# Layer 0, row 0: second output block moved from fp32 products to hi/lo split float32r products, with the start-up order on PE, ScalarE, VectorE and GpSimd adjusted

A Trainium2 kernel in raw Bass, reviewed for correctness before it was run.

## The reference

~~~python
import numpy as np
import jax
import jax.numpy as jnp
def _softmax(x, axis=-1):
    return jax.nn.softmax(x, axis=axis)
def _gelu(x):
    return jax.nn.gelu(x, approximate=True)
def _silu(x):
    return jax.nn.silu(x)
def _sigmoid(x):
    return jax.nn.sigmoid(x)
def _layernorm(x, axis=-1, eps=1e-05):
    m = jnp.mean(x, axis=axis, keepdims=True)
    v = jnp.var(x, axis=axis, keepdims=True)
    return (x - m) / jnp.sqrt(v + eps)
def _scatter_add(tgt, idx, src, axis=0):
    return tgt.at[idx].add(src)
def _segment_sum(src, seg, n):
    return jax.ops.segment_sum(src, seg, n)
kernel_name = 'mk_cond_resid_d4_seqx_r4_8db887'
def setup_inputs(seed: int=0):
    np.random.seed(seed)
    _w = jnp.asarray
    def _rec_inputs():
        import jax
        import jax.numpy as jnp
        _rk = jax.random.key(seed)
        x = 7.22e-05 + 1 * jax.random.normal(jax.random.fold_in(_rk, 1), (4, 512, 256), jnp.float32)
        _lenS = 512 - jax.random.randint(jax.random.fold_in(_rk, 7), (4,), 0, max(1, 512 // 4) + 1, jnp.int32)
        _lenS2 = 512 - jax.random.randint(jax.random.fold_in(_rk, 8), (4,), 0, max(1, 512 // 4) + 1, jnp.int32)
        cond_8 = jax.random.uniform(jax.random.fold_in(_rk, 11), (4, 8), jnp.float32, 0.0, 0.999837)
        return (x, cond_8)
    x, cond_8 = _rec_inputs()
    def _L0_cond_setup():
        import jax, jax.numpy as jnp
        import numpy as np
        key = jax.random.key(seed)
        k1, k2, k3, k4, k5 = jax.random.split(key, 5)
        B, N, T, O, G = (32, 64, 256, 256, 8)
        x = jax.random.normal(k1, (B, N, T), dtype=jnp.float32)
        y = jax.random.uniform(k2, (B, G), dtype=jnp.float32)
        weight = jax.random.normal(k3, (G, O, T), dtype=jnp.float32) * (1.0 / np.sqrt(T))
        mask = jax.random.uniform(k4, (O, T), dtype=jnp.float32)
        bias = jax.random.normal(k5, (O,), dtype=jnp.float32)
        return {'x': x, 'y': y, 'weight': weight, 'mask': mask, 'bias': bias}
    _L0_cond_all = _L0_cond_setup()
    _L0_cond_in = {k: v for k, v in _L0_cond_all.items() if k in ('weight', 'mask', 'bias')}
    del _L0_cond_all
    def _L1_cond_setup():
        import jax, jax.numpy as jnp
        import numpy as np
        B, S, D = (16, 512, 256)
        E, H = (8, 512)
        key = jax.random.key(seed)
        ks = jax.random.split(key, 8)
        scale = 0.02
        x = jax.random.normal(ks[0], (B, S, D), dtype=jnp.float32)
        opcode_onehot = jax.random.uniform(ks[1], (B, E), dtype=jnp.float32)
        W_up = jax.random.normal(ks[2], (E, H, D), dtype=jnp.float32) * scale
        b_up = jnp.zeros((E, H), dtype=jnp.float32)
        W_gate = jax.random.normal(ks[3], (E, H, D), dtype=jnp.float32) * scale
        b_gate = jnp.zeros((E, H), dtype=jnp.float32)
        W_down = jax.random.normal(ks[4], (E, D, H), dtype=jnp.float32) * scale
        b_down = jnp.zeros((E, D), dtype=jnp.float32)
        return {'x': x, 'opcode_onehot': opcode_onehot, 'W_up': W_up, 'b_up': b_up, 'W_gate': W_gate, 'b_gate': b_gate, 'W_down': W_down, 'b_down': b_down}
    _L1_cond_all = _L1_cond_setup()
    _L1_cond_in = {k: v for k, v in _L1_cond_all.items() if k in ('W_up', 'b_up', 'W_gate', 'b_gate', 'W_down', 'b_down')}
    del _L1_cond_all
    def _L2_cond_setup():
        import jax, jax.numpy as jnp
        import numpy as np
        TOP_K = 2
        NUM_MOE_LAYERS = 12
        def _gemma_mlp(x, gate_w, up_w, down_w):
            g = jnp.einsum('bsh,hi->bsi', x, gate_w)
            u = jnp.einsum('bsh,hi->bsi', x, up_w)
            return jnp.einsum('bsi,ih->bsh', jax.nn.gelu(g, approximate=True) * u, down_w)
        key = jax.random.key(seed)
        ks = jax.random.split(key, 8)
        B, S, H, I, E = (32, 64, 256, 1024, 8)
        std = 0.02
        return {'x': jax.random.normal(ks[0], (B, S, H), jnp.float32), 'router_logits': jax.random.normal(ks[1], (B, E), jnp.float32), 'skill_gate': jax.random.normal(ks[2], (E, H, I), jnp.float32) * std, 'skill_up': jax.random.normal(ks[3], (E, H, I), jnp.float32) * std, 'skill_down': jax.random.normal(ks[4], (E, I, H), jnp.float32) * std, 'shared_gate': jax.random.normal(ks[5], (H, I), jnp.float32) * std, 'shared_up': jax.random.normal(ks[6], (H, I), jnp.float32) * std, 'shared_down': jax.random.normal(ks[7], (I, H), jnp.float32) * std}
    _L2_cond_all = _L2_cond_setup()
    _L2_cond_in = {k: v for k, v in _L2_cond_all.items() if k in ('skill_gate', 'skill_up', 'skill_down', 'shared_gate', 'shared_up', 'shared_down')}
    del _L2_cond_all
    def _L3_cond_setup():
        import jax, jax.numpy as jnp
        import numpy as np
        R = 16
        ALPHA = 32.0
        SCALING = ALPHA / R
        key = jax.random.key(seed)
        ks = jax.random.split(key, 6)
        B, T, C, O, E = (16, 375, 256, 256, 8)
        x = jax.random.normal(ks[0], (B, T, C), dtype=jnp.float32)
        w = jax.random.uniform(ks[1], (B, E), dtype=jnp.float32)
        W_base = jax.random.normal(ks[2], (O, C), dtype=jnp.float32) * 0.02
        b_base = jax.random.normal(ks[3], (O,), dtype=jnp.float32) * 0.02
        As = jax.random.normal(ks[4], (E, R, C), dtype=jnp.float32) * 0.02
        Bs = jax.random.normal(ks[5], (E, O, R), dtype=jnp.float32) * 0.02
        return {'x': x, 'w': w, 'W_base': W_base, 'b_base': b_base, 'As': As, 'Bs': Bs}
    _L3_cond_all = _L3_cond_setup()
    _L3_cond_in = {k: v for k, v in _L3_cond_all.items() if k in ('W_base', 'b_base', 'As', 'Bs')}
    del _L3_cond_all
    return {'x': x, 'cond_8': cond_8, 'L0_cond_weight': _L0_cond_in['weight'], 'L0_cond_mask': _L0_cond_in['mask'], 'L0_cond_bias': _L0_cond_in['bias'], 'L1_cond_W_up': _L1_cond_in['W_up'], 'L1_cond_b_up': _L1_cond_in['b_up'], 'L1_cond_W_gate': _L1_cond_in['W_gate'], 'L1_cond_b_gate': _L1_cond_in['b_gate'], 'L1_cond_W_down': _L1_cond_in['W_down'], 'L1_cond_b_down': _L1_cond_in['b_down'], 'L2_cond_skill_gate': _L2_cond_in['skill_gate'], 'L2_cond_skill_up': _L2_cond_in['skill_up'], 'L2_cond_skill_down': _L2_cond_in['skill_down'], 'L2_cond_shared_gate': _L2_cond_in['shared_gate'], 'L2_cond_shared_up': _L2_cond_in['shared_up'], 'L2_cond_shared_down': _L2_cond_in['shared_down'], 'L3_cond_W_base': _L3_cond_in['W_base'], 'L3_cond_b_base': _L3_cond_in['b_base'], 'L3_cond_As': _L3_cond_in['As'], 'L3_cond_Bs': _L3_cond_in['Bs']}
def reference(x, cond_8, L0_cond_weight, L0_cond_mask, L0_cond_bias, L1_cond_W_up, L1_cond_b_up, L1_cond_W_gate, L1_cond_b_gate, L1_cond_W_down, L1_cond_b_down, L2_cond_skill_gate, L2_cond_skill_up, L2_cond_skill_down, L2_cond_shared_gate, L2_cond_shared_up, L2_cond_shared_down, L3_cond_W_base, L3_cond_b_base, L3_cond_As, L3_cond_Bs):
    import jax
    import jax.numpy as jnp
    def _L0_cond_ref(x, y, weight, mask, bias):
        import jax, jax.numpy as jnp
        import numpy as np
        masked_w = weight * mask[None, :, :]
        w_bot = jnp.einsum('bg,got->bot', y, masked_w)
        return jnp.einsum('bnt,bot->bno', x, w_bot) + bias
    def _L1_cond_ref(x, opcode_onehot, W_up, b_up, W_gate, b_gate, W_down, b_down):
        import jax, jax.numpy as jnp
        import numpy as np
        B, S, D = (16, 512, 256)
        E, H = (8, 512)
        expert = jnp.argmax(opcode_onehot, axis=-1)
        wu, bu = (W_up[expert], b_up[expert])
        wg, bg = (W_gate[expert], b_gate[expert])
        wd, bd = (W_down[expert], b_down[expert])
        up = jnp.einsum('bsd,bhd->bsh', x, wu) + bu[:, None, :]
        gate = jnp.einsum('bsd,bhd->bsh', x, wg) + bg[:, None, :]
        hidden = jax.nn.silu(up) * gate
        out = jnp.einsum('bsh,bdh->bsd', hidden, wd) + bd[:, None, :]
        return out
    def _L2_cond_ref(x, router_logits, skill_gate, skill_up, skill_down, shared_gate, shared_up, shared_down):
        import jax, jax.numpy as jnp
        import numpy as np
        TOP_K = 2
        NUM_MOE_LAYERS = 12
        def _gemma_mlp(x, gate_w, up_w, down_w):
            g = jnp.einsum('bsh,hi->bsi', x, gate_w)
            u = jnp.einsum('bsh,hi->bsi', x, up_w)
            return jnp.einsum('bsi,ih->bsh', jax.nn.gelu(g, approximate=True) * u, down_w)
        B = x.shape[0]
        E = skill_gate.shape[0]
        rw = jax.nn.softmax(router_logits.astype(jnp.float32), axis=-1)
        w, sel = jax.lax.top_k(rw, TOP_K)
        w = w / w.sum(axis=-1, keepdims=True)
        w = w.astype(x.dtype)
        scale = 1.0 / NUM_MOE_LAYERS
        w = scale * w + (1.0 - scale) * jax.lax.stop_gradient(w)
        dense_w = jnp.zeros((B, E), x.dtype).at[jnp.arange(B)[:, None], sel].add(w)
        def step(acc, params):
            g, u, d, we = params
            return (acc + we[:, None, None] * _gemma_mlp(x, g, u, d), None)
        out, _ = jax.lax.scan(step, jnp.zeros_like(x), (skill_gate, skill_up, skill_down, dense_w.T))
        out = out + _gemma_mlp(x, shared_gate, shared_up, shared_down)
        return out
    def _L3_cond_ref(x, w, W_base, b_base, As, Bs):
        import jax, jax.numpy as jnp
        import numpy as np
        R = 16
        ALPHA = 32.0
        SCALING = ALPHA / R
        out = jnp.einsum('btc,oc->bto', x, W_base) + b_base
        h = jnp.einsum('btc,erc->bter', x, As)
        lora = jnp.einsum('bter,eor,be->bto', h, Bs, w)
        return out + lora * SCALING
    x = x + _L0_cond_ref(x, cond_8, L0_cond_weight, L0_cond_mask, L0_cond_bias)
    x = x + _L1_cond_ref(x, cond_8, L1_cond_W_up, L1_cond_b_up, L1_cond_W_gate, L1_cond_b_gate, L1_cond_W_down, L1_cond_b_down)
    x = x + _L2_cond_ref(x, cond_8, L2_cond_skill_gate, L2_cond_skill_up, L2_cond_skill_down, L2_cond_shared_gate, L2_cond_shared_up, L2_cond_shared_down)
    x = x + _L3_cond_ref(x, cond_8, L3_cond_W_base, L3_cond_b_base, L3_cond_As, L3_cond_Bs)
    return x
_drawn_inputs = setup_inputs
def setup_inputs(seed=0):
    import zlib
    import numpy as np
    out = dict(_drawn_inputs(seed))
    spreads = {'L1_cond_b_up': (0.0, 0.8), 'L1_cond_b_gate': (0.0, 0.8), 'L1_cond_b_down': (0.0, 0.1)}
    factors = {'L3_cond_b_base': 5.68}
    for name, (base, spread) in spreads.items():
        noise = np.random.default_rng([zlib.crc32(name.encode()), seed]).standard_normal(out[name].shape)
        drawn = base * np.exp(spread * noise) if base else spread * noise
        out[name] = jnp.asarray(drawn.astype(out[name].dtype))
    for name, factor in factors.items():
        out[name] = (out[name] * factor).astype(out[name].dtype)
    return out
~~~

## The kernel before

This version passed the check below.

Parts that the change does not touch are left out, as marked.

~~~python
from contextlib import ExitStack
import numpy as np
import concourse.bass as bass
from concourse import mybir
F32 = mybir.dt.float32
F32R = mybir.dt.float32r
U32 = mybir.dt.uint32
BF16 = mybir.dt.bfloat16
ALU = mybir.AluOpType
ACT = mybir.ActivationFunctionType
AX = mybir.AxisListType
P = 128
B, T, D = 4, 512, 256
E = 8
CB = D // P
H1, H2 = 512, 1024
TILES1, TILES2 = H1 // P, H2 // P
UNITS2 = 3
WT = 3 * D
DOWN0 = 2 * D
GROUP = 4
QUAD = P // GROUP
HALVES = E // GROUP
FORE = 2 * P
RAW = 8
SPLIT = 4
AHEAD = 2
RANK = 16
LORA_SCALE = 32.0 / RANK
MOE_SCALE = 1.0 / 12
WARMUP = 18
PAD = 64
C_COND, C_REP, C_B0, C_B3, C_SEL, NCOLS = 0, 32, 36, 38, 40, 64
BU, BG, BD, NB1 = 0, TILES1, 2 * TILES1, 2 * TILES1 + CB
BLOCKS = [(1, 0, 0), (2, 0, 0), (2, 0, 1)]
# ... lines 36 to 38 left out
SIZE = [TILES1 if layer == 1 else TILES2 for layer, _, _ in BLOCKS]
FIRST = [sum(SIZE[:k]) for k in range(len(BLOCKS))]
NT = sum(SIZE)
TILES = [(n, k, i, *BLOCKS[k]) for k in range(len(BLOCKS)) for i, n in enumerate(range(FIRST[k], FIRST[k] + SIZE[k]))]
def block_at(layer, row, unit=0):
    return BLOCKS.index((layer, row, unit))
def build(nc, x_d, w0r_d, w0_d, mask_d, w1_d, b1_d, w2_d, base_d, lora_a_d, lora_b_d, out_d):
    ctx = ExitStack()
    with ctx:
        def sb(name, shape, dt=F32):
            return ctx.enter_context(nc.sbuf_tensor(name, shape, dt))
        def psum(name, shape):
            return ctx.enter_context(nc.psum_tensor(name, shape, F32))
        def sem(name):
            return ctx.enter_context(nc.semaphore(name))
# ... lines 54 to 102 left out
        lin_ps = psum("lin_ps", [P, 2, T])
        acc_ps = psum("acc_ps", [P, CB, T])
        aux_ps = psum("aux_ps", [P, CB, T])
        x0_in = [sem(f"x0_in{c}") for c in range(CB)]
        x_in = [sem(f"x_in{b}") for b in range(B)]
        w0r_in = [sem(f"w0r_in{q}") for q in range(CB * GROUP)]
        w0_in = [sem(f"w0_in{m}") for m in range(CB)]
        mask_in = [sem(f"mask_in{m}") for m in range(CB)]
        fore_in = [sem(f"fore_in{n}") for n in range(2)]
        b1_in = [sem(f"b1_in{b}") for b in range(B)]
# ... lines 113 to 120 left out
        ident_ready = sem("ident_ready")
        zeros_ready = sem("zeros_ready")
        primed_ready = sem("primed_ready")
        rep32_ready = sem("rep32_ready")
        sel_ready = sem("sel_ready")
        w0_row0_done = sem("w0_row0_done")
        w0_step = sem("w0_step")
        w0_masked_ready = sem("w0_masked_ready")
        w0_hi_ready = sem("w0_hi_ready")
        w0_lo_ready = sem("w0_lo_ready")
        l0_done = sem("l0_done")
        l0_added = sem("l0_added")
        l0_half_done = sem("l0_half_done")
        l0_half_added = sem("l0_half_added")
        x1_half_hi = sem("x1_half_hi")
        x_hi_ready = [sem(f"x_hi_ready{layer}") for layer in range(4)]
        x_lo_ready = [sem(f"x_lo_ready{layer}") for layer in range(4)]
        w_hi_ready = sem("w_hi_ready")
        w_hi_c0_ready = sem("w_hi_c0_ready")
        w_lo_ready = sem("w_lo_ready")
        w_lo_c0_ready = sem("w_lo_c0_ready")
        act_done = sem("act_done")
        lin_done = sem("lin_done")
        act_ready = sem("act_ready")
        hid_ready = sem("hid_ready")
# ... lines 146 to 162 left out
        l3_added = sem("l3_added")
        x_flat = x[:, :, :, :].rearrange("p b c t -> p (b c t)")
        cols = cols_w0[:, 0:NCOLS]
        w0 = cols_w0[:, NCOLS:NCOLS + CB * E * D].rearrange("p (m e d) -> p m e d", m=CB, e=E)
        w0r = cols_w0[:, NCOLS:NCOLS + CB * E * D].rearrange("p (m g h q d) -> p m g h q d", m=CB, g=2, h=HALVES, q=2)
        def x_part(t, b, c):
            return t[:, (b * CB + c) * T:(b * CB + c + 1) * T]
        def x_row(t, b):
            return t[:, b * CB * T:(b + 1) * CB * T]
        lora_bw = w3[:, :, 0:D]
        def w0_half(t, m):
            return t[:, m * CB * P:(m + 1) * CB * P]
        def cond(b, e):
            return cols[:, C_COND + b * E + e:C_COND + b * E + e + 1]
        def lora_bank(g):
            return [aux_ps[:, 0, :], aux_ps[:, 1, :], act_ps[:, 1, :], lin_ps[:, 1, :]][g]
        def l0_row0_half(m, half):
            return aux_ps[:, m, 0:T // 2] if half == 0 else acc_ps[:, m, T // 2:T]
        def l3_bank(b, m, t):
            if b < B - 1:
                return aux_ps[:, m, :]
            return [act_ps[:, 0, :], lin_ps[:, 0, :] if t == 0 else act_ps[:, 1, :]][m]
        L3_PIECES = [(b, m, 0, T) for b in range(B) for m in range(CB)][:-1] + [
            (B - 1, CB - 1, 0, T // 2), (B - 1, CB - 1, T // 2, T // 2)]
        def load_mask(queue, m):
            queue.dma_start(w0_half(mask[:, :], m), mask_d[:, m * D:(m + 1) * D]).then_inc(mask_in[m], 16)
        def load_x0(queue, c):
            queue.dma_start(x0[:, c, :], x_d[0, :, c * T:(c + 1) * T]).then_inc(x0_in[c], 16)
        def load_w0r(queue, q):
            a = NCOLS + q * 2 * D if q else 0
# ... lines 193 to 196 left out
        def _(sp):
# ... lines 198 to 225 left out
            for n, k, i, layer, b, u in TILES[2:]:
# ... lines 227 to 240 left out
                if n in (5, 10, 14):
                    r = {5: 1, 10: 2, 14: 3}[n]
                    sp.dma_start(x_row(x_flat, r), x_d[r, :, 0:CB * T]).then_inc(x_in[r], 16)
                if n == 4:
                    sp.wait_ge(w0_row0_done, CB)
                    for m in range(CB):
                        a = NCOLS + m * E * D
# ... lines 248 to 255 left out
        def _(pe):
            def product(out, hi, lo, cols_of, mov_hi, mov_lo, first, last, done=None, before=None, lo_ready=None):
                n = len(cols_of)
                for q, c in enumerate(cols_of):
# ... lines 260 to 270 left out
                if done is not None:
                    mm.then_inc(done, 1)
            def x_block(layer, b):
                def wait_hi(c):
                    pe.wait_ge(x_hi_ready[layer], (b - 1 if layer == 0 else b) * CB + c + 1)
                def wait_lo(c):
                    pe.wait_ge(x_lo_ready[layer], (b - 1 if layer == 0 else b) * CB + c + 1)
                return wait_hi, wait_lo
            def up_block(n, c, xh, xl):
                hi, lo = w_hi[:, n % SPLIT, :], w_lo[:, n % SPLIT, :]
# ... lines 281 to 288 left out
                product(lin_ps[:, n % 2, :], hi, lo, [(2 * c + 1) * P], xh[c:c + 1], xl[c:c + 1], c == 0, c == CB - 1,
                        lin_done if c == CB - 1 else None)
            def first_tile(n, c, kind):
                hi, lo = w_hi[:, n, :], w_lo[:, n, :]
                if kind == "hh":
                    pe.wait_ge(x_hi_ready[1], c + 1)
                    pe.wait_ge(w_hi_c0_ready if c == 0 else w_hi_ready, n + 1)
                if kind == "lh":
# ... lines 297 to 303 left out
                if last:
                    ins.then_inc(act_done, 1)
                ins = pe.matmul(lin_ps[:, n, :], w[:, (2 * c + 1) * P:(2 * c + 2) * P], mov, start=first, stop=last)
                if last:
                    ins.then_inc(lin_done, 1)
            def up(n, xh, xl, before=None):
                hi, lo = w_hi[:, n % SPLIT, :], w_lo[:, n % SPLIT, :]
# ... lines 311 to 320 left out
            def down(n):
# ... lines 322 to 325 left out
                for m in range(CB):
                    if n == 0:
                        pe.wait_ge(w0_masked_ready, m + 1)
                    if i == 0 and k >= 1:
                        pe.wait_ge(unit_added, (k - 1) * CB + m + 1)
                    product(acc_ps[:, m, :], hi, lo, [DOWN0 + m * P], [hid_hi[:, n % 2, :]], [hid_lo[:, n % 2, :]],
                            i == 0, i == SIZE[k] - 1,
                            down_done if m == CB - 1 else half_done if split_end else None)
            def x_parts(b, hi=x_hi, lo=x_lo):
                return [x_part(hi, b, c) for c in range(CB)], [x_part(lo, b, c) for c in range(CB)]
            def sum_row0(m, pieces):
                for g, h in pieces:
                    pe.wait_ge(w0r_in[(m * 2 + g) * HALVES + h], 16)
                    pe.wait_ge(sel_ready, h + 1)
                    for q in range(2):
                        a = (2 * g + q) * QUAD
                        mm = pe.matmul(acc_ps[a:a + QUAD, m, 0:D], sel[:, h, :], w0r[:, m, g, h, q, :], start=h == 0,
                                       stop=h == HALVES - 1)
                if pieces[-1] == (1, HALVES - 1):
                    mm.then_inc(w0_row0_done, 1)
            def layer0_row0(m):
                pe.wait_ge(w0_masked_ready, m + 1)
                for half in range(2):
                    for c in range(CB):
                        if m == 0 and half == 0:
                            pe.wait_ge(x0_in[c], 16)
                        ins = pe.matmul(l0_row0_half(m, half), w0_masked[:, (m * CB + c) * P:(m * CB + c + 1) * P],
                                        x0[:, c, half * T // 2:(half + 1) * T // 2], start=c == 0, stop=c == CB - 1)
                    ins.then_inc((l0_half_done, l0_done)[half], 1)
            def layer0(b, m):
                xh, xl = x_parts(b % 2, x0_hi, x0_lo)
                if b == 1:
                    pe.wait_ge(w3_lora_ready, m + 1)
                pe.wait_ge(l0_added, (b - 1) * CB + m + 1)
                if b >= 2:
                    pe.wait_ge(l3_added, (b - 2) * CB + m + 1)
                pe.wait_ge(w0_hi_ready, (b - 1) * CB + m + 1)
                pe.wait_ge(w0_lo_ready, (b - 1) * CB + m + 1)
                product(aux_ps[:, m, :], w0_hi[:, :], w0_lo[:, :], [(m * CB + c) * P for c in range(CB)],
                        xh, xl, True, True, l0_done, x_block(0, b) if m == 0 else None)
            def lora(g):
                pair, c = g // 2, g % 2
# ... lines 368 to 370 left out
                if g < 2:
                    pe.wait_ge(l0_added, g + 1)
                if g == 2:
                    pe.wait_ge(act_ready, TILES1)
# ... lines 375 to 381 left out
            def layer3(b, m):
                pe.wait_ge(w3_hi_ready, b + 1)
                pe.wait_ge(w3_lo_ready, b + 1)
                if b < B - 1:
                    pe.wait_ge(l0_added, (b + 2) * CB)
                xh, xl = x_parts(b)
                for _, _, t, count in [piece for piece in L3_PIECES if piece[:2] == (b, m)]:
# ... lines 389 to 391 left out
            def layer3_block(b, m, c):
                pe.wait_ge(w3_hi_ready, b + 1)
                pe.wait_ge(w3_lo_ready, b + 1)
                pe.wait_ge(l0_added, B * CB)
                for wait in x_block(3, b):
                    wait(c)
                product(l3_bank(b, m, 0), w3_hi[:, b, :], w3_lo[:, b, :], [c * D + m * P], [x_part(x_hi, b, c)],
                        [x_part(x_lo, b, c)], c == 0, c == CB - 1, l3_done if c == CB - 1 else None)
            pe.wait_ge(zeros_ready, 1)
            for _ in range(WARMUP):
                pe.matmul(aux_ps[:, 1, 0:2 * P], zeros[:, 0:P], zeros[:, :], start=True, stop=True)
            sum_row0(0, [(0, 0), (0, 1), (1, 0), (1, 1)])
            layer0_row0(0)
            sum_row0(1, [(0, 0), (1, 0), (0, 1), (1, 1)])
            first_tile(0, 0, "hh")
            layer0_row0(1)
            first_tile(0, 0, "lh")
            first_tile(1, 0, "hh")
            first_tile(1, 0, "lh")
            first_tile(0, 0, "hl")
            first_tile(1, 0, "hl")
            for kind in ("hh", "lh"):
                for n in range(2):
                    first_tile(n, 1, kind)
            for n in range(2):
                first_tile(n, 1, "hl")
            for n, k, i, layer, b, u in TILES[2:]:
                if n == TILES1:
                    for g in range(1, 2 * CB):
                        lora(g)
                    for c in range(CB):
                        for wait in x_block(layer, b):
                            wait(c)
                        up_block(n, c, *x_parts(b))
                else:
                    up(n, *x_parts(b), x_block(layer, b) if i == 0 else None)
                    if n < TILES1:
                        down(n - 2)
# ... lines 430 to 454 left out
        def _(act_e):
            def split_weights(n):
                act_e.wait_ge(raw_in[n % RAW], 16 * (n // RAW + 1))
                if n >= SPLIT:
                    act_e.wait_ge(down_done, n - (SPLIT - 1))
                act_e.activation(w_hi[:, n % SPLIT, :], raw[:, n % RAW, :], ACT.Copy).then_inc(w_hi_ready, 1)
            def split_first(n, part):
                a, z, landed, done = ((0, FORE, fore_in[n], w_hi_c0_ready), (FORE, WT, raw_in[n], w_hi_ready))[part]
                act_e.wait_ge(landed, 16)
                act_e.activation(w_hi[:, n, a:z], raw[:, n, a:z], ACT.Copy).then_inc(done, 1)
            def activate(n, func, bias):
                act_e.wait_ge(act_done, n + 1)
# ... lines 467 to 469 left out
            def split_hidden(n):
                act_e.wait_ge(hid_ready, n + 1)
                if n >= 2:
                    act_e.wait_ge(down_done, n - 1)
                act_e.activation(hid_hi[:, n % 2, :], hid[:, n % 2, :], ACT.Copy).then_inc(hid_hi_ready, 1)
            def split_w0(b, m):
                act_e.wait_ge(w0_masked_ready, b * CB + m + 1)
                act_e.wait_ge(l0_done, b * CB)
                act_e.activation(w0_half(w0_hi[:, :], m), w0_half(w0_masked[:, :], m), ACT.Copy).then_inc(w0_hi_ready, 1)
            def split_x0(b):
                act_e.wait_ge(x_in[b], 16)
                if b >= 2:
                    act_e.wait_ge(l0_done, (b - 1) * CB)
                for c in range(CB):
                    act_e.activation(x_part(x0_hi, b % 2, c), x_part(x_flat, b, c),
                                     ACT.Copy).then_inc(x_hi_ready[0], 1)
            def split_x(layer, b, c):
                if layer == 1:
                    act_e.wait_ge(l0_added, b * CB + c + 1)
                else:
                    act_e.wait_ge(unit_added, (block_at(1, b) if layer == 2 else block_at(2, b, 2)) * CB + c + 1)
                act_e.activation(x_part(x_hi, b, c), x_part(x_flat, b, c), ACT.Copy).then_inc(x_hi_ready[layer], 1)
            def split_lora_bw(pair):
                act_e.wait_ge(lora_bw_ready, 2 * pair + 2)
                act_e.activation(lora_bw_hi[:, 2 * pair:2 * pair + 2, :], lora_bw[:, 2 * pair:2 * pair + 2, :],
                                 ACT.Copy).then_inc(lora_bw_hi_ready, 1)
            def copy_lora(g):
                pair, c = g // 2, g % 2
                act_e.wait_ge(lora_done, g + 1)
                act_e.activation(w3[:, 2 * pair:2 * pair + 2, c * D:(c + 1) * D],
                                 lora_bank(g).rearrange("p (b d) -> p b d", b=2), ACT.Copy).then_inc(w3_lora_ready, 1)
            def split_w3(b):
                act_e.wait_ge(w3_ready, b + 1)
                act_e.activation(w3_hi[:, b, :], w3[:, b, :], ACT.Copy).then_inc(w3_hi_ready, 1)
            def func_of(k):
                return ACT.Silu if BLOCKS[k][0] == 1 else ACT.Gelu_apprx_tanh
            def prime(k):
                act_e.activation(primed[:, k:k + 1], zeros[:, k:k + 1], func_of(k)).then_inc(primed_ready, 1)
            def selectors():
                act_e.wait_ge(rep32_ready, 1)
                act_e.wait_ge(w0r_in[0], 16)
                for h in range(HALVES):
                    act_e.activation(sel[:, h, :], rep32[:, :], ACT.Copy,
                                     scale=cols[:, C_SEL + h:C_SEL + h + 1]).then_inc(sel_ready, 1)
            load_w0r(act_e, 1)
            load_w0r(act_e, 2)
            load_x0(act_e, 0)
            load_w0r(act_e, 4)
            act_e.wait_ge(zeros_ready, 1)
            act_e.activation(primed[:, len(BLOCKS):], zeros[:, 0:1], ACT.Exp).then_inc(primed_ready, 1)
            selectors()
            act_e.wait_ge(route, B + 1)
            act_e.activation(r_exp[:, :, :], r_low[:, :, :], ACT.Exp).then_inc(route_exp, 1)
            prime(0)
            for part in range(2):
                for n in range(2):
                    split_first(n, part)
            split_weights(2)
            for n, k, i, layer, b, u in TILES:
                if layer == 1 and i == 0:
                    act_e.wait_ge(b1_in[b], 16)
                activate(n, func_of(k), b1[:, b, BU + i:BU + i + 1] if layer == 1 else 0.0)
                if n == 0:
                    split_weights(n + 3)
                if n == TILES1 - 1:
                    split_weights(n + 1)
                if TILES1 <= n < NT - AHEAD:
# ... lines 537 to 540 left out
                if k >= 2 and i == 1 and BLOCKS[k - 1][0] == 1:
                    split_x(2, BLOCKS[k - 1][1], 0)
                if k >= 2 and i == 1 and BLOCKS[k - 1][0] == 2 and BLOCKS[k - 1][2] == 2:
                    split_x(3, BLOCKS[k - 1][1], 0)
                if k == 2 and i == 4:
                    split_x(1, 1, 0)
                if (layer, u, i) == (2, 1, 3) and 1 <= b < B - 1:
                    split_x(1, b + 1, 0)
                if (layer, b, u, i) == (2, 0, 2, 7) or (layer, u, i) == (2, 0, 6) and b >= 1:
                    split_w3(b)
# ... lines 551 to 556 left out
                if n == 1:
                    act_e.wait_ge(lora_a_in, 16)
                    act_e.activation(lora_a_hi[:, :], lora_a[:, :], ACT.Copy).then_inc(lora_a_hi_ready, 1)
                if n == TILES1 - 1:
                    prime(1)
# ... lines 562 to 583 left out
        def _(dve):
            step = [0]
            def routed(ins):
                step[0] += 1
                ins.then_inc(route, 1)
                dve.wait_ge(route, step[0])
            def row_cond(b):
# ... lines 591 to 599 left out
            def routing_low():
                routed(dve.tensor_tensor(r_low[:, :, :], r_top[:, :, :], r_top[:, :, 0:1].to_broadcast([P, B, E]),
                                         ALU.subtract))
            def routing_softmax():
                dve.wait_ge(route_exp, 1)
                routed(dve.tensor_reduce(r_sum[:, :], r_exp[:, :, :], AX.X, ALU.add))
                routed(dve.reciprocal(r_inv[:, :], r_sum[:, :]))
                routed(dve.tensor_tensor(r_prob[:, :, :], r_exp[:, :, 0:2], each(r_inv[:, :], 2), ALU.mult))
            def routing_total():
                routed(dve.memset(unit_w[:, :, :], 1.0))
                routed(dve.tensor_tensor(r_tot[:, :], r_prob[:, :, 0], r_prob[:, :, 1], ALU.add))
                routed(dve.reciprocal(r_inv[:, :], r_tot[:, :]))
            def routing_weight(q):
                routed(dve.tensor_tensor(r_w[:, :, q], r_prob[:, :, q], r_inv[:, :], ALU.mult))
                routed(dve.tensor_scalar(r_w12[:, :, q], r_w[:, :, q], MOE_SCALE, None, ALU.mult))
                routed(dve.scalar_tensor_tensor(out=unit_w[:, :, q], in0=r_w[:, :, q], scalar=1.0 - MOE_SCALE,
                                                in1=r_w12[:, :, q], op0=ALU.mult, op1=ALU.add))
            def by_block(t):
                return t.rearrange("p (m d) -> p m d", m=CB)
            def sum_w0(b, g):
                if b == 1:
                    if g == 0:
                        dve.wait_ge(w0_masked_ready, CB)
                        for m in range(CB):
                            dve.wait_ge(w0_in[m], 16)
                if g == 0:
                    if b >= 2:
                        dve.wait_ge(w0_masked_ready, b * CB)
                    ins = dve.tensor_scalar(by_block(w0_sum[:, :]), w0[:, :, g, :], cond(b, g), None, ALU.mult)
                else:
                    dve.wait_ge(w0_step, (b - 1) * E + g)
                    ins = dve.scalar_tensor_tensor(out=by_block(w0_sum[:, :]), in0=w0[:, :, g, :], scalar=cond(b, g),
                                                   in1=by_block(w0_sum[:, :]), op0=ALU.mult, op1=ALU.add)
                ins.then_inc(w0_step, 1)
            def mask_row0(m):
                dve.wait_ge(mask_in[m], 16)
                dve.wait_ge(w0_row0_done, m + 1)
                dve.tensor_tensor(w0_half(w0_masked[:, :], m), acc_ps[:, m, 0:D], w0_half(mask[:, :], m),
                                  ALU.mult).then_inc(w0_masked_ready, 1)
            def mask_w0(b):
                dve.wait_ge(w0_step, b * E)
                for m in range(CB):
                    dve.tensor_tensor(w0_half(w0_masked[:, :], m), w0_half(w0_sum[:, :], m), w0_half(mask[:, :], m),
                                      ALU.mult).then_inc(w0_masked_ready, 1)
            def split_w0(b, m):
                dve.wait_ge(w0_hi_ready, (b - 1) * CB + m + 1)
                dve.tensor_tensor(w0_half(w0_lo[:, :], m), w0_half(w0_masked[:, :], m),
                                  w0_half(w0_hi[:, :].bitcast(F32), m), ALU.subtract).then_inc(w0_lo_ready, 1)
            def split_x0(b, c):
                dve.wait_ge(x_hi_ready[0], (b - 1) * CB + c + 1)
                dve.tensor_tensor(x_part(x0_lo, b % 2, c), x_part(x_flat, b, c),
                                  x_part(x0_hi, b % 2, c).bitcast(F32), ALU.subtract).then_inc(x_lo_ready[0], 1)
            def split_x(layer, b, c):
                dve.wait_ge(x_hi_ready[layer], b * CB + c + 1)
                dve.tensor_tensor(x_part(x_lo, b, c), x_part(x_flat, b, c), x_part(x_hi, b, c).bitcast(F32),
                                  ALU.subtract).then_inc(x_lo_ready[layer], 1)
            def split_weights(n, part, parts=2):
                a, z = part * WT // parts, (part + 1) * WT // parts
                dve.wait_ge(w_hi_ready, n + 1)
                ins = dve.tensor_tensor(w_lo[:, n % SPLIT, a:z], raw[:, n % RAW, a:z],
                                        w_hi[:, n % SPLIT, a:z].bitcast(F32), ALU.subtract)
                if part == parts - 1:
                    ins.then_inc(w_lo_ready, 1)
            def hidden(n, bias):
                dve.wait_ge(act_ready, n + 1)
                dve.wait_ge(lin_done, n + 1)
                if bias is None:
                    ins = dve.tensor_tensor(hid[:, n % 2, :], lin_ps[:, n % 2, :], act[:, n % 2, :], ALU.mult)
                else:
                    ins = dve.scalar_tensor_tensor(out=hid[:, n % 2, :], in0=lin_ps[:, n % 2, :], scalar=bias,
                                                   in1=act[:, n % 2, :], op0=ALU.add, op1=ALU.mult)
                ins.then_inc(hid_ready, 1)
            def split_hidden(n):
                dve.wait_ge(hid_hi_ready, n + 1)
                dve.tensor_tensor(hid_lo[:, n % 2, :], hid[:, n % 2, :], hid_hi[:, n % 2, :].bitcast(F32),
                                  ALU.subtract).then_inc(hid_lo_ready, 1)
            def add_l0(b, m):
                dve.wait_ge(l0_done, b * CB + m + 1)
                dve.scalar_tensor_tensor(out=x[:, b, m, :], in0=aux_ps[:, m, :],
                                         scalar=cols[:, C_B0 + m:C_B0 + m + 1], in1=x[:, b, m, :],
                                         op0=ALU.add, op1=ALU.add).then_inc(l0_added, 1)
            def add_l0_row0(m, half, out, done):
                dve.wait_ge(*((l0_half_done, m + 1) if half == 0 else (l0_done, m + 1)))
                t, z = half * T // 2, (half + 1) * T // 2
                dve.scalar_tensor_tensor(out=out[:, t:z], in0=l0_row0_half(m, half),
                                         scalar=cols[:, C_B0 + m:C_B0 + m + 1], in1=x0[:, m, t:z], op0=ALU.add,
                                         op1=ALU.add).then_inc(done, 1)
            def x1_hi_row0(m, half):
                add_l0_row0(m, half, x_part(x_hi, 0, m), (x1_half_hi, x_hi_ready[1])[half])
            def x1_row0(m, half):
                add_l0_row0(m, half, x_part(x_flat, 0, m), (l0_half_added, l0_added)[half])
            def x1_lo_row0(m):
                dve.wait_ge(x1_half_hi, m + 1)
                dve.wait_ge(l0_half_added, m + 1)
                dve.wait_ge(l0_added, m + 1)
                split_x(1, 0, m)
            def add_block(k):
                layer, b, u = BLOCKS[k]
                if 0 < k < len(BLOCKS) - 1:
                    dve.wait_ge(down_done, FIRST[k] + SIZE[k])
                if layer == 1:
                    for m in range(CB):
                        if k == 0:
                            dve.wait_ge(*((half_done, 1) if m == 0 else (down_done, SIZE[0])))
                        dve.scalar_tensor_tensor(out=x[:, b, m, :], in0=acc_ps[:, m, :],
                                                 scalar=b1[:, b, BD + m:BD + m + 1], in1=x[:, b, m, :],
                                                 op0=ALU.add, op1=ALU.add).then_inc(unit_added, 1)
                elif k < len(BLOCKS) - 1:
                    dve.scalar_tensor_tensor(out=x_row(x_flat, b), in0=acc_ps[:, :, :].rearrange("p c t -> p (c t)"),
                                             scalar=unit_w[:, b, u:u + 1], in1=x_row(x_flat, b),
                                             op0=ALU.mult, op1=ALU.add).then_inc(unit_added, CB)
                else:
                    for c in range(CB):
                        dve.wait_ge(*((half_done, 2) if c == 0 else (down_done, NT)))
                        dve.scalar_tensor_tensor(out=x[:, b, c, :], in0=acc_ps[:, c, :], scalar=unit_w[:, b, u:u + 1],
                                                 in1=x[:, b, c, :], op0=ALU.mult, op1=ALU.add).then_inc(unit_added, 1)
            def add_base(b):
                if b == 0:
                    dve.wait_ge(base_in, 16)
                dve.wait_ge(w3_lora_ready, b + 1)
                dve.tensor_tensor(w3[:, b, :], w3[:, b, :], base[:, :], ALU.add).then_inc(w3_ready, 1)
            def split_w3(b):
                dve.wait_ge(w3_hi_ready, b + 1)
                dve.tensor_tensor(w3_lo[:, b, :], w3[:, b, :], w3_hi[:, b, :].bitcast(F32),
                                  ALU.subtract).then_inc(w3_lo_ready, 1)
            def add_l3(first, end):
                for q in range(first, end):
                    b, m, t, count = L3_PIECES[q]
                    dve.wait_ge(l3_done, q + 1)
                    dve.scalar_tensor_tensor(out=x[:, b, m, t:t + count], in0=l3_bank(b, m, t)[:, t:t + count],
                                             scalar=cols[:, C_B3 + m:C_B3 + m + 1], in1=x[:, b, m, t:t + count],
                                             op0=ALU.add, op1=ALU.add).then_inc(l3_added, 1)
            def between(n, k, i, layer, b, u):
                def both(f, *args):
# ... lines 734 to 783 left out
                if (layer, u, i) == (2, 1, 4) and 1 <= b < B - 1:
                    both(split_x, 1, b + 1)
                if (layer, u, i) == (2, 0, 3) and 1 <= b < B - 1:
                    add_l3((b - 1) * CB, b * CB)
# ... lines 788 to 792 left out
            dve.wait_ge(ident_ready, 1)
            dve.tensor_reduce(rep32[:, :], ident[:, :].rearrange("p (g j) -> p j g", g=GROUP), AX.X,
                              ALU.add).then_inc(rep32_ready, 1)
            routing_values(0)
            routing_expert(0)
            for b in range(1, B):
                routing_values(b)
            routing_low()
            for b in range(1, B):
                routing_expert(b)
            dve.tensor_scalar(rep_scaled[:, :], cols[:, C_REP:C_REP + B], LORA_SCALE, None,
                              ALU.mult).then_inc(rep_scaled_ready, 1)
            mask_row0(0)
            x1_hi_row0(0, 0)
            x1_hi_row0(0, 1)
            x1_row0(0, 0)
            mask_row0(1)
            x1_row0(0, 1)
            x1_lo_row0(0)
            for half in range(2):
                x1_hi_row0(1, half)
            for half in range(2):
                x1_row0(1, half)
            x1_lo_row0(1)
            dve.wait_ge(w_lo_ready, 2)
            split_weights(2, 0, 1)
            for n, k, i, layer, b, u in TILES:
                if layer == 1 and i == 0:
                    dve.wait_ge(b1_in[b], 16)
                hidden(n, b1[:, b, BG + i:BG + i + 1] if layer == 1 else None)
                ahead = n + 3 if n == 0 else n + AHEAD
                if (n == 0 or n >= TILES1) and ahead < NT:
                    split_weights(ahead, 0)
                if n == TILES1 - 1:
                    split_weights(n + 1, 0)
                if i == 0 and k >= 2:
# ... lines 829 to 836 left out
            for c in range(CB):
                split_x(3, B - 1, c)
            add_l3((B - 2) * CB, len(L3_PIECES))
        @block.gpsimd
        def _(pool):
            pool.wait_ge(zeros_ready, 1)
            pool.affine_select(out=ident[:, :], in_=zeros[:, 0:P], pattern=[[1, P]], compare_op=ALU.not_equal, fill=1.0,
                               base=0, channel_multiplier=-1).then_inc(ident_ready, 1)
            def split_first(n, part):
                a, z, split, done = ((0, FORE, w_hi_c0_ready, w_lo_c0_ready), (FORE, WT, w_hi_ready, w_lo_ready))[part]
                pool.wait_ge(split, n + 1)
                pool.tensor_tensor(w_lo[:, n, a:z], raw[:, n, a:z], w_hi[:, n, a:z].bitcast(F32),
                                   ALU.subtract).then_inc(done, 1)
            split_first(0, 0)
            split_first(1, 0)
            split_first(0, 1)
            split_first(1, 1)
            pool.wait_ge(rep_scaled_ready, 1)
            pool.wait_ge(lora_b_in, 16)
            for b in range(B):
                pool.tensor_scalar(lora_bw[:, b, :], lora_b[:, :], rep_scaled[:, b:b + 1], None,
                                   ALU.mult).then_inc(lora_bw_ready, 1)
            for b in range(B):
                pool.wait_ge(lora_bw_ready, b + 1)
                pool.wait_ge(lora_bw_hi_ready, b // 2 + 1)
                pool.tensor_tensor(lora_bw_lo[:, b, :], lora_bw[:, b, :], lora_bw_hi[:, b, :].bitcast(F32),
                                   ALU.subtract).then_inc(lora_bw_lo_ready, 1)
            pool.wait_ge(lora_a_hi_ready, 1)
            pool.tensor_tensor(lora_a_lo[:, :], lora_a[:, :], lora_a_hi[:, :].bitcast(F32),
                               ALU.subtract).then_inc(lora_a_lo_ready, 1)
def kernel(x, cond_8, L0_cond_weight, L0_cond_mask, L0_cond_bias, L1_cond_W_up, L1_cond_b_up, L1_cond_W_gate,
           L1_cond_b_gate, L1_cond_W_down, L1_cond_b_down, L2_cond_skill_gate, L2_cond_skill_up, L2_cond_skill_down,
# ... lines 869 to 872 left out
    def arr(a):
        return np.asarray(a)
    def in_blocks(a):
        a = np.swapaxes(arr(a), -1, -2)
        a = a.reshape(*a.shape[:-2], CB, P, a.shape[-1])
        return np.swapaxes(a, -3, -2)
    def tiles(a, lin, down):
        n, _, h = a.shape
        both = np.stack([w.reshape(n, CB, P, h // P, P).transpose(0, 3, 2, 1, 4) for w in (a, lin)], axis=-2)
        return np.concatenate([both.reshape(n, h // P, P, 2 * D), down.reshape(n, h // P, P, D)], axis=-1)
    def by_half(a):
        a = a.reshape(*a.shape[:-1], CB, P)
# ... lines 885 to 919 left out
    args = [nc.dram_tensor(name, a.shape, F32, kind="ExternalInput").ap() for name, a in arrays.items()]
    out = nc.dram_tensor("out", (B, P, CB, T), F32, kind="ExternalOutput").ap()
# ... lines 922 to 925 left out
~~~

## The change

The first batch row's layer 0 used plain fp32 matmuls for both output blocks. The second block now uses the three-product hi/lo scheme of the later rows: ScalarE rounds `x0` into slot 0 of `x0_hi`, GpSimd forms `x0_lo`, and VectorE writes the masked weight straight into `w0_hi` and its remainder into `w0_lo`. The whole block then accumulates in one bank, `aux_ps[:, 1, :]`, so its additions run once over all of T instead of in halves. The first two expert tiles' products are also reordered so that each runs as soon as its operands are likely to be ready.

~~~diff
--- before.py
+++ after.py
@@ -129,8 +129,12 @@
         w0_hi_ready = sem("w0_hi_ready")
         w0_lo_ready = sem("w0_lo_ready")
         l0_done = sem("l0_done")
         l0_added = sem("l0_added")
+        x0_first_hi = sem("x0_first_hi")
+        x0_first_lo = sem("x0_first_lo")
+        w0_last_hi = sem("w0_last_hi")
+        w0_last_lo = sem("w0_last_lo")
         l0_half_done = sem("l0_half_done")
         l0_half_added = sem("l0_half_added")
         x1_half_hi = sem("x1_half_hi")
         x_hi_ready = [sem(f"x_hi_ready{layer}") for layer in range(4)]
@@ -175,10 +179,10 @@
         def cond(b, e):
             return cols[:, C_COND + b * E + e:C_COND + b * E + e + 1]
         def lora_bank(g):
             return [aux_ps[:, 0, :], aux_ps[:, 1, :], act_ps[:, 1, :], lin_ps[:, 1, :]][g]
-        def l0_row0_half(m, half):
-            return aux_ps[:, m, 0:T // 2] if half == 0 else acc_ps[:, m, T // 2:T]
+        def l0_row0_half(half):
+            return aux_ps[:, 0, 0:T // 2] if half == 0 else acc_ps[:, 0, T // 2:T]
         def l3_bank(b, m, t):
             if b < B - 1:
                 return aux_ps[:, m, :]
             return [act_ps[:, 0, :], lin_ps[:, 0, :] if t == 0 else act_ps[:, 1, :]][m]
@@ -342,17 +346,31 @@
                         mm = pe.matmul(acc_ps[a:a + QUAD, m, 0:D], sel[:, h, :], w0r[:, m, g, h, q, :], start=h == 0,
                                        stop=h == HALVES - 1)
                 if pieces[-1] == (1, HALVES - 1):
                     mm.then_inc(w0_row0_done, 1)
-            def layer0_row0(m):
-                pe.wait_ge(w0_masked_ready, m + 1)
+            def layer0_row0_whole():
+                pe.wait_ge(w0_masked_ready, 1)
                 for half in range(2):
                     for c in range(CB):
-                        if m == 0 and half == 0:
+                        if half == 0:
                             pe.wait_ge(x0_in[c], 16)
-                        ins = pe.matmul(l0_row0_half(m, half), w0_masked[:, (m * CB + c) * P:(m * CB + c + 1) * P],
+                        ins = pe.matmul(l0_row0_half(half), w0_masked[:, c * P:(c + 1) * P],
                                         x0[:, c, half * T // 2:(half + 1) * T // 2], start=c == 0, stop=c == CB - 1)
                     ins.then_inc((l0_half_done, l0_done)[half], 1)
+            def layer0_row0_split():
+                wh, wl = [[t[:, (CB + c) * P:(CB + c + 1) * P] for c in range(CB)] for t in (w0_hi, w0_lo)]
+                out = aux_ps[:, 1, :]
+                pe.wait_ge(w0_last_hi, 1)
+                pe.wait_ge(x0_first_hi, CB)
+                for c in range(CB):
+                    pe.matmul(out, wh[c], x_part(x0_hi, 0, c), start=c == 0, stop=False)
+                pe.wait_ge(x0_first_lo, CB)
+                for c in range(CB):
+                    pe.matmul(out, wh[c], x_part(x0_lo, 0, c), start=False, stop=False)
+                pe.wait_ge(w0_last_lo, 1)
+                for c in range(CB):
+                    ins = pe.matmul(out, wl[c], x_part(x0_hi, 0, c), start=False, stop=c == CB - 1)
+                ins.then_inc(l0_done, 1)
             def layer0(b, m):
                 xh, xl = x_parts(b % 2, x0_hi, x0_lo)
                 if b == 1:
                     pe.wait_ge(w3_lora_ready, m + 1)
@@ -400,22 +418,23 @@
             pe.wait_ge(zeros_ready, 1)
             for _ in range(WARMUP):
                 pe.matmul(aux_ps[:, 1, 0:2 * P], zeros[:, 0:P], zeros[:, :], start=True, stop=True)
             sum_row0(0, [(0, 0), (0, 1), (1, 0), (1, 1)])
-            layer0_row0(0)
+            layer0_row0_whole()
             sum_row0(1, [(0, 0), (1, 0), (0, 1), (1, 1)])
             first_tile(0, 0, "hh")
-            layer0_row0(1)
+            layer0_row0_split()
             first_tile(0, 0, "lh")
             first_tile(1, 0, "hh")
             first_tile(1, 0, "lh")
             first_tile(0, 0, "hl")
             first_tile(1, 0, "hl")
-            for kind in ("hh", "lh"):
-                for n in range(2):
-                    first_tile(n, 1, kind)
-            for n in range(2):
-                first_tile(n, 1, "hl")
+            first_tile(0, 1, "hh")
+            first_tile(0, 1, "lh")
+            first_tile(1, 1, "hh")
+            first_tile(0, 1, "hl")
+            first_tile(1, 1, "lh")
+            first_tile(1, 1, "hl")
             for n, k, i, layer, b, u in TILES[2:]:
                 if n == TILES1:
                     for g in range(1, 2 * CB):
                         lora(g)
@@ -520,8 +539,11 @@
             selectors()
             act_e.wait_ge(route, B + 1)
             act_e.activation(r_exp[:, :, :], r_low[:, :, :], ACT.Exp).then_inc(route_exp, 1)
             prime(0)
+            for c in range(CB):
+                act_e.wait_ge(x0_in[c], 16)
+                act_e.activation(x_part(x0_hi, 0, c), x0[:, c, :], ACT.Copy).then_inc(x0_first_hi, 1)
             for part in range(2):
                 for n in range(2):
                     split_first(n, part)
             split_weights(2)
@@ -630,13 +652,24 @@
                     dve.wait_ge(w0_step, (b - 1) * E + g)
                     ins = dve.scalar_tensor_tensor(out=by_block(w0_sum[:, :]), in0=w0[:, :, g, :], scalar=cond(b, g),
                                                    in1=by_block(w0_sum[:, :]), op0=ALU.mult, op1=ALU.add)
                 ins.then_inc(w0_step, 1)
-            def mask_row0(m):
-                dve.wait_ge(mask_in[m], 16)
-                dve.wait_ge(w0_row0_done, m + 1)
-                dve.tensor_tensor(w0_half(w0_masked[:, :], m), acc_ps[:, m, 0:D], w0_half(mask[:, :], m),
+            def mask_row0_whole():
+                dve.wait_ge(mask_in[0], 16)
+                dve.wait_ge(w0_row0_done, 1)
+                dve.tensor_tensor(w0_half(w0_masked[:, :], 0), acc_ps[:, 0, 0:D], w0_half(mask[:, :], 0),
                                   ALU.mult).then_inc(w0_masked_ready, 1)
+            def mask_row0_split():
+                dve.wait_ge(mask_in[1], 16)
+                dve.wait_ge(w0_row0_done, 2)
+                dve.tensor_tensor(w0_half(w0_hi[:, :], 1), acc_ps[:, 1, 0:D], w0_half(mask[:, :], 1),
+                                  ALU.mult).then_inc(w0_last_hi, 1)
+                dve.tensor_tensor(w0_half(w0_masked[:, :], 1), acc_ps[:, 1, 0:D], w0_half(mask[:, :], 1),
+                                  ALU.mult).then_inc(w0_masked_ready, 1)
+                dve.wait_ge(w0_last_hi, 1)
+                dve.wait_ge(w0_masked_ready, 2)
+                dve.tensor_tensor(w0_half(w0_lo[:, :], 1), w0_half(w0_masked[:, :], 1),
+                                  w0_half(w0_hi[:, :].bitcast(F32), 1), ALU.subtract).then_inc(w0_last_lo, 1)
             def mask_w0(b):
                 dve.wait_ge(w0_step, b * E)
                 for m in range(CB):
                     dve.tensor_tensor(w0_half(w0_masked[:, :], m), w0_half(w0_sum[:, :], m), w0_half(mask[:, :], m),
@@ -677,23 +710,16 @@
                 dve.wait_ge(l0_done, b * CB + m + 1)
                 dve.scalar_tensor_tensor(out=x[:, b, m, :], in0=aux_ps[:, m, :],
                                          scalar=cols[:, C_B0 + m:C_B0 + m + 1], in1=x[:, b, m, :],
                                          op0=ALU.add, op1=ALU.add).then_inc(l0_added, 1)
-            def add_l0_row0(m, half, out, done):
-                dve.wait_ge(*((l0_half_done, m + 1) if half == 0 else (l0_done, m + 1)))
+            def add_l0_row0_half(half, out, done):
                 t, z = half * T // 2, (half + 1) * T // 2
-                dve.scalar_tensor_tensor(out=out[:, t:z], in0=l0_row0_half(m, half),
-                                         scalar=cols[:, C_B0 + m:C_B0 + m + 1], in1=x0[:, m, t:z], op0=ALU.add,
-                                         op1=ALU.add).then_inc(done, 1)
-            def x1_hi_row0(m, half):
-                add_l0_row0(m, half, x_part(x_hi, 0, m), (x1_half_hi, x_hi_ready[1])[half])
-            def x1_row0(m, half):
-                add_l0_row0(m, half, x_part(x_flat, 0, m), (l0_half_added, l0_added)[half])
-            def x1_lo_row0(m):
-                dve.wait_ge(x1_half_hi, m + 1)
-                dve.wait_ge(l0_half_added, m + 1)
-                dve.wait_ge(l0_added, m + 1)
-                split_x(1, 0, m)
+                dve.scalar_tensor_tensor(out=out[:, t:z], in0=l0_row0_half(half), scalar=cols[:, C_B0:C_B0 + 1],
+                                         in1=x0[:, 0, t:z], op0=ALU.add, op1=ALU.add).then_inc(done, 1)
+            def add_l0_row0_last(out, done):
+                dve.wait_ge(l0_done, 2)
+                dve.scalar_tensor_tensor(out=out, in0=aux_ps[:, 1, :], scalar=cols[:, C_B0 + 1:C_B0 + 2],
+                                         in1=x0[:, 1, :], op0=ALU.add, op1=ALU.add).then_inc(done, 1)
             def add_block(k):
                 layer, b, u = BLOCKS[k]
                 if 0 < k < len(BLOCKS) - 1:
                     dve.wait_ge(down_done, FIRST[k] + SIZE[k])
@@ -801,20 +827,24 @@
             for b in range(1, B):
                 routing_expert(b)
             dve.tensor_scalar(rep_scaled[:, :], cols[:, C_REP:C_REP + B], LORA_SCALE, None,
                               ALU.mult).then_inc(rep_scaled_ready, 1)
-            mask_row0(0)
-            x1_hi_row0(0, 0)
-            x1_hi_row0(0, 1)
-            x1_row0(0, 0)
-            mask_row0(1)
-            x1_row0(0, 1)
-            x1_lo_row0(0)
-            for half in range(2):
-                x1_hi_row0(1, half)
-            for half in range(2):
-                x1_row0(1, half)
-            x1_lo_row0(1)
+            mask_row0_whole()
+            dve.wait_ge(l0_half_done, 1)
+            add_l0_row0_half(0, x_part(x_hi, 0, 0), x1_half_hi)
+            dve.wait_ge(l0_done, 1)
+            add_l0_row0_half(1, x_part(x_hi, 0, 0), x_hi_ready[1])
+            add_l0_row0_half(0, x_part(x_flat, 0, 0), l0_half_added)
+            mask_row0_split()
+            add_l0_row0_half(1, x_part(x_flat, 0, 0), l0_added)
+            dve.wait_ge(x1_half_hi, 1)
+            dve.wait_ge(l0_half_added, 1)
+            dve.wait_ge(l0_added, 1)
+            split_x(1, 0, 0)
+            add_l0_row0_last(x_part(x_hi, 0, 1), x_hi_ready[1])
+            add_l0_row0_last(x_part(x_flat, 0, 1), l0_added)
+            dve.wait_ge(l0_added, 2)
+            split_x(1, 0, 1)
             dve.wait_ge(w_lo_ready, 2)
             split_weights(2, 0, 1)
             for n, k, i, layer, b, u in TILES:
                 if layer == 1 and i == 0:
@@ -846,8 +876,12 @@
                 a, z, split, done = ((0, FORE, w_hi_c0_ready, w_lo_c0_ready), (FORE, WT, w_hi_ready, w_lo_ready))[part]
                 pool.wait_ge(split, n + 1)
                 pool.tensor_tensor(w_lo[:, n, a:z], raw[:, n, a:z], w_hi[:, n, a:z].bitcast(F32),
                                    ALU.subtract).then_inc(done, 1)
+            for c in range(CB):
+                pool.wait_ge(x0_first_hi, c + 1)
+                pool.tensor_tensor(x_part(x0_lo, 0, c), x0[:, c, :], x_part(x0_hi, 0, c).bitcast(F32),
+                                   ALU.subtract).then_inc(x0_first_lo, 1)
             split_first(0, 0)
             split_first(1, 0)
             split_first(0, 1)
             split_first(1, 1)
~~~

## The check

The check is the build for the chip, then a run in the instruction-level simulator with its race detector on. The run must end, and the outputs must be finite and agree with the reference within bounds. The ways it can end:

A. it passes
B. a data race: two accesses to the same memory (SBUF, PSUM or DRAM) that nothing orders, a PSUM bank conflict among them
C. a semaphore race: a wait that different increments can meet, or an increment or clear that is not ordered with a wait and can change what the wait sees
D. deadlock or hang: instructions wait on each other for ever, whether the build finds the cycle, the simulator stops, or the run times out
E. NaN or inf turns up in an output or on the way
F. wrong values: finite, but they differ from the reference by more than the check allows
G. a read of memory that was never written or still holds another tile's data, or an access out of bounds
H. the build refuses the kernel: no space, an operand or instruction that the hardware rules do not allow, or a check of the builder such as low-precision accumulation
I. the chip stops the program with an error

## The review, before the run

**Reused slots (most risk).** Row 0 now occupies slot 0 of `x0_hi`/`x0_lo` and half 1 of `w0_hi`/`w0_lo`, which later rows overwrite.
- `split_x0(2)` writes slot 0 after `act_e.wait_ge(l0_done, (b - 1) * CB)`, which is 2. The second `l0_done` comes from the last matmul of `layer0_row0_split`, so every PE read has finished. Row 1 uses slot 1.
- ScalarE's `split_w0(1, m)` waits `l0_done >= 2`. PE reaches that only after `w0_last_hi` and `w0_last_lo`, so VectorE's own read of `w0_hi` is covered too.
- VectorE's later writes of `x0_lo` and `w0_lo` follow `x_hi_ready[0]` and `w0_hi_ready`, which come after those ScalarE writes.
- GpSimd's reads of `x0` and `x0_hi` precede `x0_first_lo`, which PE waits to 2 before it can give `l0_done` 2.

**PSUM.**
- `aux_ps[:, 1, :]` is 512 fp32, exactly one bank. Only PE warm-up wrote it before, and the first split product has `start=c == 0`. The other five have `start=False`, and only the last has `stop`.
- Its next writer is `lora(1)`, which waits `l0_added >= 2`. That increment is on the second of the two VectorE reads.
- `acc_ps[:, 1, 0:D]` is now read twice. `w0_masked_ready` reaches 2 on the second read, and `down(0)` waits `m + 1`. PE no longer writes the upper half of that bank in row 0's layer 0.
- Block 0 still alternates between `aux_ps[:, 0]` and `acc_ps[:, 0]`. While VectorE reads these, PE writes other banks.

**Counts.**
- `l0_done`, `l0_added`, `w0_masked_ready` and `x_hi_ready[1]` still total 2 for row 0, in the same block order.
- `l0_half_done`, `x1_half_hi` and `l0_half_added` fall from 2 to 1. Every visible wait on them asks for 1; the old waits for 2 were in the removed helpers.
- `x0_first_hi` (ScalarE), `x0_first_lo` (GpSimd), `w0_last_hi` and `w0_last_lo` (VectorE) each have one incrementing engine.
- `x_hi_ready[0]` is untouched, so the row 1 offset `(b - 1) * CB` stays right.

**Same-engine dependencies.** `mask_row0_split` waits `w0_last_hi` 1 and `w0_masked_ready` 2 before subtracting. Both `split_x(1, 0, c)` calls follow waits for the `x` and `x_hi` writes. The dropped wait inside `add_l0_row0_half` is replaced by explicit waits earlier in the same queue.

**Deadlock.**
- PE runs `layer0_row0_whole`, `sum_row0(1)`, `first_tile(0, 0, "hh")`, then the split block.
- VectorE needs `l0_done` 1 before `mask_row0_split`, and PE has given it by then. The `hh` product needs `x_hi_ready[1]` 1, which VectorE gives before that mask step.
- ScalarE's new copies need only the `x0` loads, so GpSimd's subtraction follows, then the weight splits.
- The reordered `first_tile` calls need `w_lo_ready` 1 earlier, but GpSimd provides it without depending on later PE work. `act_done` still rises for tile 0, then tile 1, in separate banks.

**Initialisation and shapes.**
- ScalarE waits `x0_in[c]` before it reads `x0`.
- `(CB + c) * P` selects columns 256 to 511, matching `w0_half(..., 1)`.
- Operands go through the same tensors and `bitcast(F32)` forms as rows 1 to 3. No SBUF is added.

**Numerics.** The sum is hh + h·xlo + wlo·h, dropping lo·lo as the later rows do. `w0_lo` comes from the unrounded product, and `x_lo` from the unrounded `x`.

**Least trusted.** The tensor declarations are not shown. If slot 0 of `x0_hi`/`x0_lo` shared storage with something live at start-up, this would clobber it, but nothing visible suggests that. A hidden wait for 2 on one of the shortened half semaphores would hang.

Chances: A 90%, B 3%, C 1%, D 2%, E 0.5%, F 2%, G 0.5%, H 1%, I 0%.

Forecast: A

## The result

The version passed the check. It also gave the right result on a Trainium2 chip.

## Why

The pass, and the right result on a Trainium2 chip, agree with the orderings below. No run with a part left out is shown, so every counterfactual here is not run.

**Bank `aux_ps[:, 1, :]`.** PE's warm-up writes part of this bank with zeros. `layer0_row0_split` is later in the same PE queue and opens with `start=c == 0`. The five products after it have `start=False`, so they add. The skill's "PSUM — Partial Sum Buffer" page says that an opening matmul clears the accumulate bits of the whole bank in the quadrants it writes. A second `start=True` at any of the five would therefore have dropped the sums before it.

VectorE reads the bank twice through `add_l0_row0_last`, after `dve.wait_ge(l0_done, 2)`. The second read raises `l0_added` to 2, and `lora(1)` waits for `g + 1`, which is 2.

**Banks of `acc_ps`.** `mask_row0_split` reads `acc_ps[:, 1, 0:D]` twice, and only the second read raises `w0_masked_ready`. `down(0)` waits for `m + 1`, so block 1 is covered.

For block 0 that wait needs only 1, which is reached before VectorE reads the upper half of `acc_ps[:, 0, :]`. The data closes this gap. `down(0)` multiplies by `hid_hi`, which comes from `hid`, and `hidden(0)` stands after both reads in VectorE's queue; the wait on `hid_hi` itself is in lines left out. A printed wait closes it too: PE's `first_tile(0, 1, "hh")`, ahead of `down(0)` in PE's queue, waits for `x_hi_ready[1]` at 2, which VectorE raises after both reads.

**Same-engine dependency on VectorE.** The subtraction that forms `w0_lo` reads `w0_masked` and `w0_hi`, both written just before it. It is held by `dve.wait_ge(w0_last_hi, 1)` and `dve.wait_ge(w0_masked_ready, 2)`. The skill's "VectorE: DVE Perf Modes" page says queue order alone does not make such a read safe. Moving the `w0_masked_ready` increment to the first multiply would have left the second write unguarded.

**Counts.** Row 0 has its own four semaphores. `layer0(1, m)` waits for `w0_hi_ready` and `w0_lo_ready` at `(b - 1) * CB + m + 1`, and `x_block(0, 1)` starts its counts at 1. Had row 0 raised these shared semaphores, row 1's waits could have been met too early by row 0's increments.

`l0_done` still gets two increments in row 0: one from the second half of block 0 and one from the last split product. `l0_half_done` now gets one, and the new code waits for 1. An old-style wait for 2 would have hung VectorE.

**Reuse.** `split_x0(2)` overwrites slot 0 of `x0_hi` after `l0_done` reaches 2. ScalarE's `split_w0(1, m)` waits for the same value. PE gives it only after its last read, and after waiting for `x0_first_lo` at `CB` and `w0_last_lo` at 1. That covers GpSimd's and VectorE's reads as well. The later VectorE writes of `x0_lo` and `w0_lo` follow those ScalarE writes.

**Progress.** In PE order, `layer0_row0_whole` gives `l0_done` 1 before `sum_row0(1, …)`. VectorE needs that value before `mask_row0_split`. It gives `x_hi_ready[1]` 1 before the mask, so PE's `first_tile(0, 0, "hh")` does not wait on anything behind it. ScalarE's new copies wait only for `x0_in`.

**Numerics.** `w0_lo` and `x0_lo` are remainders of the unrounded values. Of the four partial products only lo times lo is dropped. VectorE writing a rounded tile directly has a precedent: the earlier version wrote `x_hi` that way and passed. The regrouped `first_tile` calls keep hh, lh, hl order within each tile's banks.

The evidence does not settle the tensor declarations, the waits in the omitted parts of `first_tile` and `down`, or how much error margin remains.

## On a chip

A simulator pass is not a run on the chip, where by the skill's "PSUM — Partial Sum Buffer" page a PSUM collision raises an error and can give wrong data. For this version the stated run on a Trainium2 chip gave the right result; how often it was run is not shown.

## The review in hindsight

The forecast was right. The deciding step was to count both the shared and the new semaphores, and to see that "each have one incrementing engine" and that `x_hi_ready[0]` is untouched, so row 1's offsets stay valid. Together with `l0_done` still totalling 2, that closed the reuse of slot 0 and of half 1.

One step was thinner than its wording. For block 0 the review says "While VectorE reads these, PE writes other banks", without naming what holds `down(0)` off the upper half of `acc_ps[:, 0, :]`. The visible `w0_masked_ready` wait of 1 does not do it. The dependency through `hid_hi`, made after `hidden(0)` in VectorE's queue, does, and so does PE's earlier wait for `x_hi_ready[1]` at 2. The conclusion was sound, but the ordering behind it was not stated.

The remaining worry, a wait for 2 on a shortened half semaphore, was rightly marked as resting on unseen lines, and the pass speaks against it.

## What to carry to other kernels

When a start-up case is moved onto buffers that a steady loop reuses, check that the loop's first overwrite waits for a value given only after every start-up reader has finished, on all engines. Give the start-up case its own semaphores, or recount every offset in the loop's waits. Where a PSUM bank's reuse is not covered by its nearest wait, follow the operands of the next matmul back to the last reader before accepting or rejecting it. A same-engine read of a value just written needs a wait from which that write's completion follows, or an explicit drain; queue order alone does not make it safe.
